# A change to a kernel

A Trainium2 kernel in raw Bass. Each change is traced through the code before it is run; then its result is given, and at the end why.

## The inputs

From the reference program:

~~~python
kernel_name = 'mk_adj_resnorm_d1_adj_r2_10e70f'
_drawn_inputs = setup_inputs
def setup_inputs(seed: int=0):
    np.random.seed(seed)
    _w = jnp.asarray
    def _rec_inputs():
        import jax
        import jax.numpy as jnp
        _gk = jax.random.key(seed)
        x = 7.22e-05 + 1 * jax.random.normal(jax.random.fold_in(_gk, 1), (64, 128, 256), jnp.float32)
        _a = jax.random.bernoulli(jax.random.fold_in(_gk, 2), 0.125, (128, 128))
        _a = jnp.logical_or(_a, jnp.swapaxes(_a, -1, -2))
        _a = jnp.logical_or(_a, jnp.eye(128, dtype=bool))
        _af = _a.astype(jnp.float32)
        _af = _af * jax.random.uniform(jax.random.fold_in(_gk, 3), (128, 128), jnp.float32, 0.05, 0.00390622)
        adj = _af
        return (x, adj)
    x, adj = _rec_inputs()
    def _L0_gnn_setup():
        import jax, jax.numpy as jnp
        import numpy as np
        B, N, D, T = (64, 128, 256, 3)
        def _lin(v, W, b):
            return jnp.einsum('...i,oi->...o', v, W) + b
        key = jax.random.key(seed)
        ks = jax.random.split(key, 12)
        s2 = 1.0 / np.sqrt(2 * D)
        s1 = 1.0 / np.sqrt(D)
        return {'x': jax.random.normal(ks[0], (B, N, D), jnp.float32), 'in_mat': jax.random.uniform(ks[1], (N, N), jnp.float32) / N, 'out_mat': jax.random.uniform(ks[2], (N, N), jnp.float32) / N, 'w3_w': jax.random.normal(ks[3], (D, 2 * D), jnp.float32) * s2, 'w3_b': jnp.zeros((D,), jnp.float32), 'u3_w': jax.random.normal(ks[4], (D, D), jnp.float32) * s1, 'u3_b': jnp.zeros((D,), jnp.float32), 'w4_w': jax.random.normal(ks[5], (D, 2 * D), jnp.float32) * s2, 'w4_b': jnp.zeros((D,), jnp.float32), 'w5_w': jax.random.normal(ks[6], (D, 2 * D), jnp.float32) * s2, 'w5_b': jnp.zeros((D,), jnp.float32), 'u5_w': jax.random.normal(ks[7], (D, D), jnp.float32) * s1, 'u5_b': jnp.zeros((D,), jnp.float32)}
    _L0_gnn_all = _L0_gnn_setup()
    _L0_gnn_in = {k: v for k, v in _L0_gnn_all.items() if k in ('w3_w', 'w3_b', 'u3_w', 'u3_b', 'w4_w', 'w4_b', 'w5_w', 'w5_b', 'u5_w', 'u5_b')}
    del _L0_gnn_all
    return {'x': x, 'adj': adj, 'L0_gnn_w3_w': _L0_gnn_in['w3_w'], 'L0_gnn_w3_b': _L0_gnn_in['w3_b'], 'L0_gnn_u3_w': _L0_gnn_in['u3_w'], 'L0_gnn_u3_b': _L0_gnn_in['u3_b'], 'L0_gnn_w4_w': _L0_gnn_in['w4_w'], 'L0_gnn_w4_b': _L0_gnn_in['w4_b'], 'L0_gnn_w5_w': _L0_gnn_in['w5_w'], 'L0_gnn_w5_b': _L0_gnn_in['w5_b'], 'L0_gnn_u5_w': _L0_gnn_in['u5_w'], 'L0_gnn_u5_b': _L0_gnn_in['u5_b']}
def setup_inputs(seed=0):
    import zlib
    import numpy as np
    out = dict(_drawn_inputs(seed))
    spreads = {'L0_gnn_w3_b': (0.0, 0.442),
     'L0_gnn_u3_b': (0.0, 0.387),
     'L0_gnn_w4_b': (0.0, 0.8),
     'L0_gnn_w5_b': (0.0, 0.1),
     'L0_gnn_u5_b': (0.0, 0.1)}
    factors = {'L0_gnn_w4_w': 3.296}
    for name, (base, spread) in spreads.items():
        noise = np.random.default_rng([zlib.crc32(name.encode()), seed]).standard_normal(out[name].shape)
        drawn = base * np.exp(spread * noise) if base else spread * noise
        out[name] = jnp.asarray(drawn.astype(out[name].dtype))
    for name, factor in factors.items():
        out[name] = (out[name] * factor).astype(out[name].dtype)
    return out
~~~

## The kernel

This version passes the check below. Parts that the changes do not touch are left out, as marked.

~~~python
import math
from contextlib import ExitStack
import concourse.bass as bass
from concourse import mybir
F32 = mybir.dt.float32
F32R = mybir.dt.float32r
ALU = mybir.AluOpType
ACT = mybir.ActivationFunctionType
STEPS = 3
SLOTS = 4
P = 128
EPS = 1e-5
def build(nc, x_rows, first_rows, second_rows, lead, x_cols, w3_t, w4_t, w5_t, u5_t, biases, out_rows):
    N, B, D = out_rows.shape
    ROWS = 512
    GB = ROWS // N
    C = D // P
    HB = GB // 2
    HALF = ROWS // 2
    FR = STEPS * SLOTS
    ROUNDS = B // (GB * SLOTS)
    BLK = 32
    QUADS = P // BLK
    LINE = C * GB * BLK
    WIDE = QUADS * LINE
    DMA = 16
    assert N == P and C == 2 and GB == 4 and ROUNDS * GB * SLOTS == B
    turned_h = [nc.dram_tensor(f"turned_h{k}", [P, QUADS, LINE], F32).ap() for k in range(2)]
    turned_a = nc.dram_tensor("turned_a", [P, QUADS, LINE], F32).ap()
    ctx = ExitStack()
    with ctx:
        def sb(name, shape, dt=F32):
            return ctx.enter_context(nc.sbuf_tensor(name, shape, dt))
        def ps(name):
            return ctx.enter_context(nc.psum_tensor(name, [P, 2, ROWS], F32))
        def sem(name):
            return ctx.enter_context(nc.semaphore(name))
# ... lines 38 to 52 left out
        BZ, BR, BV = range(3)
        xT = [lead_in[:, C * D:].rearrange("p (c r) -> p c r", c=C)]
        xT += [sb(f"xT{q}", [P, C, ROWS]) for q in range(1, SLOTS)]
        hT = [sb(f"hT{q}", [P, C, ROWS]) for q in range(SLOTS)]
        hn = [sb(f"hn{q}", [P, QUADS, C, GB, BLK]) for q in range(SLOTS)]
        stats = [sb(f"stats{q}", [P, GB, 6]) for q in range(SLOTS)]
        meanvar = [sb(f"meanvar{q}", [P, GB, 2]) for q in range(SLOTS)]
        var_eps = [sb(f"var_eps{q}", [P, GB]) for q in range(SLOTS)]
        neg_mean = [sb(f"neg_mean{q}", [P, GB]) for q in range(SLOTS)]
        rstd = [sb(f"rstd{q}", [P, GB]) for q in range(SLOTS)]
        shift = [sb(f"shift{q}", [P, GB]) for q in range(SLOTS)]
        x_in = [sb(f"x_in{k}", [P, QUADS, C, GB, BLK]) for k in range(2)]
# ... lines 65 to 82 left out
        rh_lo = sb("rh_lo", [P, C, ROWS], F32R)
        dz = sb("dz", [P, C, ROWS])
        ps_v, ps_a = ps("ps_v"), ps("ps_a")
        ps_g = [ps(f"ps_g{k}") for k in range(2)]
        def f32(t):
            return t.bitcast(F32)
        def half(t, h):
            return t[:, :, h * HALF:(h + 1) * HALF]
        def by_chunk(bank):
            return bank.rearrange("p (c r) -> p c r", c=C)
        def flat(t):
            return t.rearrange("p f c b i -> p (f c b i)")
        def by_block(t):
            return t[:, :, :].rearrange("p q (x i) -> p q x i", i=BLK)
        def quads_first(t):
            return t[:, :, :].rearrange("p c (b q s) -> p q (c b) s", q=QUADS, s=BLK)
        def by_batch(bank):
            return bank.rearrange("p (b d) -> p b d", b=HB)
# ... lines 101 to 111 left out
        xT_first = [lead_loaded, sem("xT_first1")]
        xh_ready = [sem(f"xh_ready{q}") for q in range(SLOTS)]
        moved = [sem(f"moved{q}") for q in range(SLOTS)]
        stats_ready = [sem(f"stats_ready{q}") for q in range(SLOTS)]
        meanvar_ready = [sem(f"meanvar_ready{q}") for q in range(SLOTS)]
        var_eps_ready = [sem(f"var_eps_ready{q}") for q in range(SLOTS)]
        neg_mean_ready = [sem(f"neg_mean_ready{q}") for q in range(SLOTS)]
        rstd_ready = [sem(f"rstd_ready{q}") for q in range(SLOTS)]
        shift_ready = [sem(f"shift_ready{q}") for q in range(SLOTS)]
        normed = [sem(f"normed{q}") for q in range(SLOTS)]
        hb_ready = sem("hb_ready")
        hb_parked = [sem(f"hb_parked{k}") for k in range(2)]
        rows_second = sem("rows_second")
        adj_hi_ready, adj_lo_ready = sem("adj_hi_ready"), sem("adj_lo_ready")
        hn_hi_ready, hn_lo_ready = sem("hn_hi_ready"), sem("hn_lo_ready")
        ab_ready, ab_parked, a_moved = sem("ab_ready"), sem("ab_parked"), sem("a_moved")
        y_transposed = sem("y_transposed")
        hT_hi_ready = sem("hT_hi_ready")
        hT_lo_ready = sem("hT_lo_ready")
        a_ready = sem("a_ready")
        a_hi_ready = sem("a_hi_ready")
        a_lo_ready = sem("a_lo_ready")
        rpre_ready = sem("rpre_ready")
        r_ready = sem("r_ready")
        zpre_ready = sem("zpre_ready")
        z_ready = sem("z_ready")
        rh_ready = sem("rh_ready")
        rh_hi_ready = sem("rh_hi_ready")
        rh_lo_ready = sem("rh_lo_ready")
        vpre_ready = sem("vpre_ready")
        v_ready = sem("v_ready")
        d_ready = sem("d_ready")
        zd_ready = sem("zd_ready")
        h_ready = sem("h_ready")
        tail_zpre, tail_z, tail_zd, tail_h = sem("tail_zpre"), sem("tail_z"), sem("tail_zd"), sem("tail_h")
        tail_centred_last = sem("tail_centred_last")
        tail_variance = sem("tail_variance")
        tail_normed = [sem(f"tail_normed{b}") for b in range(GB)]
        tail_centred = [sem(f"tail_centred{hf}") for hf in range(2)]
        tail_stored = sem("tail_stored")
        pool_passed, dve_passed = sem("pool_passed"), sem("dve_passed")
        def frames(i, j):
            return FR * i + (j + 1)
        def moves(i, j):
            return QUADS * DMA * (STEPS * i + j // SLOTS + 1)
        def parks(i, j):
            return DMA * (FR // 2 * i + j // 2 + 1)
        def turn(i, q):
            return SLOTS // 2 * i + (q // 2 + 1)
        def split_aggregates(i, j):
            return FR * i + (j - 1)
        def rows_loads(i, q):
            return DMA * (turn(i, q) - 1)
        def after(i, j, n):
            return (i, j + n) if j + n < FR else (i + 1, j + n - FR)
        def xT_loads(i, q):
            return DMA * (i if q == 0 else i + 1)
        def frame_before(i, j):
            return (i, j - 1) if j > 0 else (i - 1, FR - 1)
        def two_before(i, j):
            return (i, j - 2) if j >= 2 else (i - 1, j - 2 + FR)
        def h_of(j):
            return xT[j] if j < SLOTS else hT[j % SLOTS]
        PREPARED = (W4, W5, W3, U5)
        SUMMED = {W4: 1, W5: 2, W3: 4}
        def weight(k):
            return square[k - U3] if k in (U3, U5) else wsum[k]
        def y_bank(q, b):
            if q == SLOTS - 2:
                return by_batch(ps_a[:, b // HB, :])[:, b % HB, :]
            if b < HB:
                return ps_g[0][:, b, 0:D]
            return ps_v[:, b - HB, 0:D]
        block = ctx.enter_context(nc.Block())
        @block.sync
        def _(sp):
            def load_cols(i, q):
                sp.dma_start(xT[q][:, :, :], x_cols[bass.ds(SLOTS * i + q, 1), :, :, :]
                             .rearrange("g p c r -> p (g c) r")).then_inc(xT_loaded[q], DMA)
            def load_rows(i, q):
                sp.dma_start(flat(x_in[q % 2][:, :, :, :, :]),
                             x_rows[bass.ds(SLOTS * i + q, 1), :, :].rearrange("g p x -> p (g x)"))\
                  .then_inc(x_loaded[q % 2], DMA)
            def reload_rows(i, q):
                oi, oq = (i, q - 2) if q >= 2 else (i - 1, q + 2)
                sp.wait_ge(hn_lo_ready, split_aggregates(oi, oq))
                load_rows(i, q)
            def park_h(i, j):
                sp.wait_ge(hb_ready, frames(i, j))
                sp.dma_start(turned_h[j % 2], hb[j % 2][:, :, :]).then_inc(hb_parked[j % 2], DMA)
            def move_h(i, j):
                sp.wait_ge(hb_parked[j % 2], parks(i, j))
                for n in range(QUADS):
                    sp.dma_start(hn[j % SLOTS][n * BLK:(n + 1) * BLK, :, :, :, :].rearrange("r f c b i -> r f (c b i)"),
                                 turned_h[j % 2][:, n, :].rearrange("(f r) x -> r f x", f=QUADS))\
                      .then_inc(moved[j % SLOTS], DMA)
            def park_a(i, j):
                sp.wait_ge(ab_ready, split_aggregates(i, j))
                sp.dma_start(turned_a, ab[:, :, :]).then_inc(ab_parked, DMA)
            def move_a(i, j, first=False):
                sp.wait_ge(ab_parked, DMA * split_aggregates(i, j))
                if not first:
                    sp.wait_ge(a_lo_ready, 2 * frames(*frame_before(i, j)))
                for f in range(QUADS):
                    sp.dma_start(aT[f * BLK:(f + 1) * BLK, :, :],
                                 turned_a[:, f, :].rearrange("(n r) x -> r n x", n=QUADS)).then_inc(a_moved, DMA)
            def store(i, q):
                sp.wait_ge(normed[q], GB * (i + 1))
                sp.dma_start(out_rows[:, bass.ds((SLOTS * i + q) * GB, GB), :],
                             y[q % 2][:, :, :]).then_inc(stored[q % 2], DMA)
# ... lines 222 to 241 left out
            def load_wide(k):
                sp.dma_start(wide[k][:, :, :, :], wide_in[k]).then_inc(w_loaded[k], DMA)
            sp.wait_ge(neg_half_ready, 1)
            sp.dma_start(xT[0][:, 1, :], x_cols[0, :, 1, :]).then_inc(xT_first[1], DMA)
            load_wide(W4)
            sp.dma_start(bias_in[:, :, :], biases).then_inc(bias_loaded, DMA)
# ... lines 248 to 258 left out
            EARLY = SLOTS
            for j in range(1, EARLY):
                frame(0, j, False, False)
            with sp.Fori(1, ROUNDS) as i:
                for j in range(EARLY, FR):
                    frame(i - 1, j, True, True)
                for j in range(EARLY):
                    frame(i, j, True, True)
            last = ROUNDS - 1
            for j in range(EARLY, FR - 1):
                frame(last, j, True, False, second=j + 2 < FR)
            for q in (0, 1, 2):
                store(last, q)
            for hf in range(2):
                for b in range(hf * HB, (hf + 1) * HB):
                    sp.wait_ge(tail_normed[b], 1)
                sp.dma_start(out_rows[:, B - GB + hf * HB:B - GB + (hf + 1) * HB, :],
                             y_tail[:, hf * HB:(hf + 1) * HB, :]).then_inc(tail_stored, DMA)
            sp.wait_ge(stored[0], DMA * (SLOTS // 2 * ROUNDS + 1))
            sp.wait_ge(stored[1], DMA * (SLOTS // 2 * ROUNDS))
            sp.wait_ge(tail_stored, DMA * 2)
        @block.tensor
        def _(pe):
            def product(dst, lhs_hi, lhs_lo, rhs_hi, rhs_lo, first, last):
                nc.tensor.matmul(dst, lhs_lo, rhs_hi, start=first, stop=False, skip_group_check=True)
                nc.tensor.matmul(dst, lhs_hi, rhs_lo, start=False, stop=False, skip_group_check=True)
                return nc.tensor.matmul(dst, lhs_hi, rhs_hi, start=False, stop=last, skip_group_check=True)
            def dense(dst, k, oc, hi, lo, start, stop):
                for kc in range(C):
                    cols = slice(oc * P, (oc + 1) * P)
                    done = product(dst[:, oc, :], wt_hi[k][:, kc, cols], wt_lo[k][:, kc, cols],
                                   hi[:, kc, :], lo[:, kc, :], start and kc == 0, stop and kc == C - 1)
                return done
            def first_aggregate(j):
                pe.wait_ge(rows_second if j == 1 else rows_first, DMA)
                for hf in range(2):
                    bank = by_chunk(ps_a[:, hf, :])
                    for bb in range(HB):
                        b = hf * HB + bb
                        for c in range(C):
                            done = nc.tensor.matmul(bank[:, c, bb * N:(bb + 1) * N],
                                                    x_first[j][:, b, c * P:(c + 1) * P],
                                                    adjT[:, :], start=True, stop=True)
                    done.then_inc(a_ready, 1)
            def aggregate(i, j, first=False):
                pe.wait_ge(hn_hi_ready, split_aggregates(i, j))
                pe.wait_ge(hn_lo_ready, split_aggregates(i, j))
                if first:
                    pe.wait_ge(adj_lo_ready, 1)
                    pe.wait_ge(a_lo_ready, 2 * frames(0, 1))
                else:
                    pe.wait_ge(ab_ready, split_aggregates(*frame_before(i, j)))
                for k in range(2):
                    cols = slice(k * ROWS, (k + 1) * ROWS)
                    product(ps_a[:, k, :], adjT_hi[:, :], adjT_lo[:, :], hn_hi[:, cols], hn_lo[:, cols],
                            True, True).then_inc(a_ready, 1)
            def u_product(i, j):
                pe.wait_ge(hT_hi_ready, C * frames(i, j))
                pe.wait_ge(hT_lo_ready, C * frames(i, j))
                for oc in range(C):
                    dense(ps_g[j % 2], U3, oc, hT_hi, hT_lo, True, False)
            def update_product(i, j, carry):
                if carry or j >= 2:
                    pe.wait_ge(z_ready, C * frames(*two_before(i, j)))
                u_product(i, j)
            def gate_r(i, j):
                pe.wait_ge(a_hi_ready, 2 * frames(i, j))
                pe.wait_ge(a_lo_ready, 2 * frames(i, j))
                for oc in range(C):
                    dense(ps_g[j % 2], W4, oc, aT_hi, aT_lo, False, True).then_inc(rpre_ready, 1)
            def gate_z(i, j):
                for oc in range(C):
                    pe.wait_ge(r_ready, C * frames(i, j) - 1 + oc)
                    dense(ps_g[j % 2], W3, oc, aT_hi, aT_lo, False, True).then_inc(zpre_ready, 1)
            def value(i, j, carry):
                for oc in range(C):
                    if carry or j > 0:
                        pe.wait_ge(d_ready, C * frames(*frame_before(i, j)) - 1 + oc)
                    dense(ps_v, W5, oc, aT_hi, aT_lo, True, False)
            def second_half(i, j, carry):
                gate_r(i, j)
                value(i, j, carry)
                if j < FR - 1:
                    gate_z(i, j)
            def candidate(i, j):
                pe.wait_ge(rh_hi_ready, C * frames(i, j))
                pe.wait_ge(rh_lo_ready, C * frames(i, j))
                for oc in range(C):
                    dense(ps_v, U5, oc, rh_hi, rh_lo, False, True).then_inc(vpre_ready, 1)
            def weight_ready(k):
                pe.wait_ge(wt_hi_ready, PREPARED.index(k) + 1)
                pe.wait_ge(wt_lo_ready, PREPARED.index(k) + 1)
            def part(dst, w, k, oc, kc, state, start, stop):
                return nc.tensor.matmul(dst[:, oc, :], w[k][:, kc, oc * P:(oc + 1) * P], state[:, kc, :],
                                        start=start, stop=stop, skip_group_check=True)
# ... lines 354 to 382 left out
            def keep_warm(n):
                for _ in range(n):
                    nc.tensor.transpose(ps_g[0][:, 0, 0:P], ident[:, :], ident[:, :])
# ... lines 386 to 402 left out
            def frame(i, j, carry):
                second_half(i, j, carry)
                update_product(*after(i, j, 1), carry)
                aggregate(*after(i, j, 2))
                candidate(i, j)
            first_round()
            with nc.Fori(1, ROUNDS, engines=(pe.engine,), hint_back_edge=True) as i:
                update_product(i - 1, FR - 1, True)
                aggregate(i, 0)
# ... lines 412 to 419 left out
                second_half(i, FR - 2, True)
            last = ROUNDS - 1
            candidate(last, FR - 2)
            update_product(last, FR - 1, True)
            gate_r(last, FR - 1)
            def output(q, c, dst):
                for b in range(GB):
                    done = nc.tensor.transpose(by_batch(dst[:, b // HB, :])[:, b % HB, c * P:(c + 1) * P],
                                               hT[q][:, c, b * N:(b + 1) * N], ident[:, :])
                    if c == C - 1 and b % HB == HB - 1:
                        done.then_inc(y_transposed, 1)
            def last_gate_z(oc, hf):
                rows = slice(hf * HALF, (hf + 1) * HALF)
                for kc in range(C):
                    cols = slice(oc * P, (oc + 1) * P)
                    done = product(ps_g[1][:, oc, rows], wt_hi[W3][:, kc, cols], wt_lo[W3][:, kc, cols],
                                   aT_hi[:, kc, rows], aT_lo[:, kc, rows], False, kc == C - 1)
                done.then_inc(tail_zpre, 1)
            def last_output(c):
                for b in range(HB):
                    done = nc.tensor.transpose(y_bank(SLOTS - 1, b)[:, c * P:(c + 1) * P],
                                               hT[SLOTS - 1][:, c, b * N:(b + 1) * N], ident[:, :])
                if c == C - 1:
                    done.then_inc(y_transposed, 1)
            def last_part(source, c, start, stop):
                whole = nc.tensor.matmul(y_bank(SLOTS - 1, HB), source[:, c, HB * N:(HB + 1) * N],
                                         centring[:, (1 - c) * P:(3 - c) * P],
                                         start=start, stop=stop, skip_group_check=True)
                if stop:
                    whole.then_inc(y_transposed, 1)
                done = nc.tensor.matmul(y_bank(SLOTS - 1, GB - 1)[:, c * P:(c + 1) * P],
                                        source[:, c, (GB - 1) * N:GB * N], ident[:, :],
                                        start=start, stop=stop, skip_group_check=True)
                if stop:
                    done.then_inc(y_transposed, 1)
            pe.wait_ge(a_lo_ready, 2 * frames(last, FR - 1))
            for c in range(C):
                pe.wait_ge(h_ready, C * frames(last, FR - 2) - 1 + c)
                output(SLOTS - 2, c, ps_a)
            value(last, FR - 1, True)
            candidate(last, FR - 1)
            pe.wait_ge(r_ready, C * frames(last, FR - 1))
            for hf in range(2):
                for oc in range(C):
                    if hf == 1:
                        pe.wait_ge(tail_z, oc + 1)
                    last_gate_z(oc, hf)
            pe.wait_ge(z_ready, C * frames(last, FR - 2))
            for c in range(C):
                pe.wait_ge(tail_h, c + 1)
                last_output(c)
            pe.wait_ge(d_ready, C * frames(last, FR - 1))
            pe.wait_ge(xh_ready[SLOTS - 1], last + 1)
            pe.wait_ge(centring_ready, 1)
            last_part(xT[SLOTS - 1], C - 1, True, False)
            pe.wait_ge(tail_h, 3)
            last_part(hT[SLOTS - 1], 0, False, False)
            pe.wait_ge(tail_zd, 2 * C)
            last_part(dz, C - 1, False, True)
        @block.scalar
        def _(act):
            def first_a_high(j, hf):
                act.wait_ge(a_ready, 2 * frames(0, j) - 1 + hf)
                nc.scalar.copy(half(aT_hi, hf), by_chunk(ps_a[:, hf, :])).then_inc(a_hi_ready, 1)
            def a_high(i, j):
                act.wait_ge(a_moved, QUADS * DMA * split_aggregates(i, j))
                nc.scalar.copy(quads_first(aT_hi), by_block(aT)).then_inc(a_hi_ready, 2)
            def hn_high(i, j):
                if j < SLOTS:
                    act.wait_ge(x_loaded[j % 2], rows_loads(i, j))
                    src = x_in[j % 2]
                else:
                    act.wait_ge(moved[j % SLOTS], moves(i, j - SLOTS))
                    src = hn[j % SLOTS]
                nc.scalar.copy(hn_hi[:, :], flat(src[:, :, :, :, :])).then_inc(hn_hi_ready, 1)
            def h_high(i, j, c, first=False):
                if first:
                    act.wait_ge(xT_first[c], DMA)
                elif j < SLOTS:
                    act.wait_ge(xT_loaded[j], xT_loads(i, j))
                else:
                    act.wait_ge(h_ready, C * frames(i, j - SLOTS) - 1 + c)
                nc.scalar.copy(hT_hi[:, c, :], h_of(j)[:, c, :]).then_inc(hT_hi_ready, 1)
            def tanh_v(i, j):
                for oc in range(C):
                    act.wait_ge(vpre_ready, C * frames(i, j) - 1 + oc)
                    nc.scalar.activation(ps_v[:, oc, :], ps_v[:, oc, :], ACT.Tanh,
                                         bias=bias[:, BV, oc:oc + 1]).then_inc(v_ready, 1)
            def normalise(i, q):
                act.wait_ge(shift_ready[q], i + 1)
                act.wait_ge(stored[q % 2], DMA * turn(i, q))
                for b in range(GB):
                    nc.scalar.activation(y[q % 2][:, b, :].rearrange("p (c f i) -> p f c i", c=C, f=QUADS),
                                         hn[q][:, :, :, b, :], ACT.Identity, bias=shift[q][:, b:b + 1],
                                         scale=rstd[q][:, b:b + 1]).then_inc(normed[q], 1)
                act.wait_ge(normed[q], GB * (i + 1))
                act.dma_start(out_rows[:, bass.ds((SLOTS * i + q) * GB, GB), :],
                              y[q % 2][:, :, :]).then_inc(stored[q % 2], DMA)
# ... lines 518 to 555 left out
            def weight_high(k):
                if k in SUMMED:
                    act.wait_ge(wsum_ready, SUMMED[k])
                else:
                    act.wait_ge(w_loaded[k], DMA)
                nc.scalar.copy(wt_hi[k][:, :, :], weight(k)[:, :, :]).then_inc(wt_hi_ready, 1)
# ... lines 562 to 573 left out
            for j in range(1, FR - 2):
                frame(0, j, False, (0, j + 1), (0, j + 2))
            with act.Fori(1, ROUNDS) as i:
                frame(i - 1, FR - 2, True, (i - 1, FR - 1), (i, 0))
                frame(i - 1, FR - 1, True, (i, 0), (i, 1))
                for j in range(FR - 2):
                    frame(i, j, True, (i, j + 1), (i, j + 2))
            last = ROUNDS - 1
            frame(last, FR - 2, True, (last, FR - 1), None)
            j = FR - 1
            def scale(q, b):
                act.wait_ge(shift_ready[q], ROUNDS)
                if b == 0:
                    act.wait_ge(stored[q % 2], DMA * turn(last, q))
                if q == SLOTS - 2:
                    nc.scalar.activation(y[q % 2][:, b, :], y_bank(q, b), ACT.Identity, bias=shift[q][:, b:b + 1],
                                         scale=rstd[q][:, b:b + 1]).then_inc(normed[q], 1)
                else:
                    nc.scalar.activation(y[q % 2][:, b, :].rearrange("p (c f i) -> p f c i", c=C, f=QUADS),
                                         hn[q][:, :, :, b, :], ACT.Identity, bias=shift[q][:, b:b + 1],
                                         scale=rstd[q][:, b:b + 1]).then_inc(normed[q], 1)
            def last_tanh(frame_of, oc):
                act.wait_ge(vpre_ready, C * frames(last, frame_of) - 1 + oc)
                nc.scalar.activation(ps_v[:, oc, :], ps_v[:, oc, :], ACT.Tanh,
                                     bias=bias[:, BV, oc:oc + 1]).then_inc(v_ready, 1)
            tanh_v(last, j - 1)
            for oc in range(C):
                scale(0, oc)
                act.wait_ge(rpre_ready, C * frames(last, j) - 1 + oc)
                nc.scalar.activation(r_sb[:, oc, :], ps_g[1][:, oc, :], ACT.Sigmoid,
                                     bias=bias[:, BR, oc:oc + 1]).then_inc(r_ready, 1)
            scale(0, 2)
            for oc in range(C):
                act.wait_ge(rh_ready, C * frames(last, j) - 1 + oc)
                nc.scalar.copy(rh_hi[:, oc, :], rh[:, oc, :]).then_inc(rh_hi_ready, 1)
            scale(0, 3)
            for b in range(HB):
                scale(1, b)
            last_tanh(j, 0)
            last_tanh(j, 1)
            for hf in range(2):
                for oc in range(C):
                    rows = slice(hf * HALF, (hf + 1) * HALF)
                    act.wait_ge(tail_zpre, C * hf + oc + 1)
                    nc.scalar.activation(z[1][:, oc, rows], ps_g[1][:, oc, rows], ACT.Sigmoid,
                                         bias=bias[:, BZ, oc:oc + 1]).then_inc(tail_z, 1)
                if hf == 0:
                    scale(2, 0)
            for b in range(1, GB):
                scale(2, b)
            q = SLOTS - 1
            def centre(b):
                act.wait_ge(neg_mean_ready[q], last + 1 + b // HB)
                nc.scalar.activation(y_tail[:, b, :], y_bank(q, b), ACT.Identity,
                                     bias=neg_mean[q][:, b:b + 1]).then_inc(tail_centred[b // HB], 1)
            def scale_centred(b):
                act.wait_ge(rstd_ready[q], last + 1 + b // HB)
                act.wait_ge(tail_centred[b // HB], 1)
                nc.scalar.activation(y_tail[:, b, :], y_tail[:, b, :], ACT.Identity,
                                     scale=rstd[q][:, b:b + 1]).then_inc(tail_normed[b], 1)
            act.wait_ge(y_transposed, 4)
            nc.scalar.activation(y_tail[:, HB, :], y_bank(q, HB), ACT.Square, scale=1.0 / math.sqrt(D),
                                 accum_out=meanvar[q][:, HB, 1:2]).then_inc(tail_variance, 1)
            centre(0)
            scale_centred(0)
            act.wait_ge(rstd_ready[q], last + 2)
            act.wait_ge(tail_variance, 1)
            nc.scalar.activation(y_tail[:, HB, :], y_bank(q, HB), ACT.Identity,
                                 scale=rstd[q][:, HB:HB + 1]).then_inc(tail_normed[HB], 1)
        @block.vector
        def _(dve):
            def statistics(i, q):
                dve.wait_ge(moved[q], moves(i, FR - SLOTS + q))
                for b in range(GB):
                    nc.vector.bn_stats(stats[q][:, b, :], hn[q][:, :, :, b, :]).then_inc(stats_ready[q], 1)
                dve.wait_ge(stats_ready[q], GB * (i + 1))
                dve.sem_inc(dve_passed, 1)
                for b in range(GB):
                    nc.vector.bn_aggr(meanvar[q][:, b, :], stats[q][:, b, :]).then_inc(meanvar_ready[q], 1)
            def transpose_blocks(i, j, again):
                dve.wait_ge(h_ready, C * frames(i, j))
                if again:
                    bi, bj = (i, j - 2) if j >= 2 else (i - 1, j - 2 + FR)
                    dve.wait_ge(moved[bj % SLOTS], moves(bi, bj))
                nc.vector.transpose(by_block(hb[j % 2]), quads_first(hT[j % SLOTS])).then_inc(hb_ready, 1)
            def transpose_a(i, j, first=False):
                dve.wait_ge(a_ready, 2 * frames(i, j))
                if not first:
                    dve.wait_ge(a_moved, QUADS * DMA * split_aggregates(*frame_before(i, j)))
                nc.vector.transpose(ab[:, :, :].rearrange("p q x -> p (q x)"),
                                    ps_a[:, :, :].rearrange("p k x -> p (k x)")).then_inc(ab_ready, 1)
            def first_a_low(j, hf):
                dve.wait_ge(a_hi_ready, 2 * frames(0, j) - 1 + hf)
                nc.vector.tensor_tensor(half(aT_lo, hf), by_chunk(ps_a[:, hf, :]), f32(half(aT_hi, hf)),
                                        ALU.subtract).then_inc(a_lo_ready, 1)
            def a_low(i, j):
                dve.wait_ge(a_hi_ready, 2 * frames(i, j))
                nc.vector.tensor_tensor(quads_first(aT_lo), by_block(aT), f32(quads_first(aT_hi)),
                                        ALU.subtract).then_inc(a_lo_ready, 2)
            def hn_low(i, j):
                dve.wait_ge(hn_hi_ready, split_aggregates(i, j))
                src = x_in[j % 2] if j < SLOTS else hn[j % SLOTS]
                nc.vector.tensor_tensor(hn_lo[:, :], flat(src[:, :, :, :, :]), f32(hn_hi[:, :]),
                                        ALU.subtract).then_inc(hn_lo_ready, 1)
            def add_x(i, j):
                q = j % SLOTS
                dve.wait_ge(h_ready, C * frames(i, j))
                nc.vector.tensor_tensor(xT[q][:, :, :], xT[q][:, :, :], hT[q][:, :, :],
                                        ALU.add).then_inc(xh_ready[q], 1)
            def v_minus_h(i, j, c):
                dve.wait_ge(v_ready, C * frames(i, j) - 1 + c)
                nc.vector.tensor_tensor(dz[:, c, :], ps_v[:, c, :], h_of(j)[:, c, :],
                                        ALU.subtract).then_inc(d_ready, 1)
            def times_z(i, j, c):
                dve.wait_ge(d_ready, C * frames(i, j) - 1 + c)
                nc.vector.tensor_tensor(dz[:, c, :], dz[:, c, :], z[j % 2][:, c, :],
                                        ALU.mult).then_inc(zd_ready, 1)
            def new_h(i, j, c):
                dve.wait_ge(zd_ready, C * frames(i, j) - 1 + c)
                base = h_of(j)
                if j >= FR - SLOTS:
                    base = xT[j % SLOTS]
                    dve.wait_ge(xh_ready[j % SLOTS], i + 1)
                nc.vector.tensor_tensor(hT[j % SLOTS][:, c, :], dz[:, c, :], base[:, c, :],
                                        ALU.add).then_inc(h_ready, 1)
            def times_r(i, j, c):
                dve.wait_ge(r_ready, C * frames(i, j) - 1 + c)
                nc.vector.tensor_tensor(rh[:, c, :], r_sb[:, c, :], h_of(j)[:, c, :],
                                        ALU.mult).then_inc(rh_ready, 1)
            def rh_low(i, j, c):
                dve.wait_ge(rh_hi_ready, C * frames(i, j) - 1 + c)
                nc.vector.tensor_tensor(rh_lo[:, c, :], rh[:, c, :], f32(rh_hi[:, c, :]),
                                        ALU.subtract).then_inc(rh_lo_ready, 1)
            def h_low(i, j, c):
                dve.wait_ge(hT_hi_ready, C * frames(i, j) - 1 + c)
                nc.vector.tensor_tensor(hT_lo[:, c, :], h_of(j)[:, c, :], f32(hT_hi[:, c, :]),
                                        ALU.subtract).then_inc(hT_lo_ready, 1)
            def frame(i, j, carry, following, second, first=False, final=False):
                before = carry or j > 0
# ... lines 713 to 736 left out
                if first:
# ... lines 738 to 741 left out
                    nc.vector.tensor_tensor(adjT_lo[:, :], adjT[:, :], f32(adjT_hi[:, :]),
                                            ALU.subtract).then_inc(adj_lo_ready, 1)
                    for hf in range(2):
                        first_a_low(1, hf)
# ... lines 746 to 762 left out
            def sum_halves(k):
                dve.wait_ge(w_loaded[k], DMA)
                nc.vector.tensor_tensor(wsum[k][:, :, :], wide[k][:, 0, :, :], wide[k][:, 1, :, :],
                                        ALU.add).then_inc(wsum_ready, 1)
            def subtract_r():
                dve.wait_ge(wsum_ready, SUMMED[W3] - 1)
                nc.vector.tensor_tensor(wsum[W3][:, :, :], wsum[W3][:, :, :], wsum[W4][:, :, :],
                                        ALU.subtract).then_inc(wsum_ready, 1)
            def weight_low(k):
                dve.wait_ge(wt_hi_ready, PREPARED.index(k) + 1)
                nc.vector.tensor_tensor(wt_lo[k][:, :, :], weight(k)[:, :, :], f32(wt_hi[k][:, :, :]),
                                        ALU.subtract).then_inc(wt_lo_ready, 1)
            dve.wait_ge(lead_loaded, DMA)
            nc.vector.tensor_copy(wt_hi[U3][:, :, :], square[0][:, :, :]).then_inc(u3_hi_ready, 1)
            dve.wait_ge(u3_hi_ready, 1)
            nc.vector.tensor_tensor(wt_lo[U3][:, :, :], square[0][:, :, :], f32(wt_hi[U3][:, :, :]),
                                    ALU.subtract).then_inc(u3_lo_ready, 1)
            h_low(0, 0, 0)
            sum_halves(W4)
# ... lines 782 to 786 left out
            for b, (l, r) in ((BZ, (0, 1)), (BR, (2, 1)), (BV, (3, 4))):
                nc.vector.tensor_tensor(bias[:, b, :], bias_in[:, l, :], bias_in[:, r, :],
                                        ALU.add).then_inc(bias_ready, 1)
            sum_halves(W5)
            sum_halves(W3)
# ... lines 792 to 794 left out
            for j in range(1, FR - 2):
                frame(0, j, False, (0, j + 1), (0, j + 2))
            with dve.Fori(1, ROUNDS) as i:
                frame(i - 1, FR - 2, True, (i - 1, FR - 1), (i, 0))
                frame(i - 1, FR - 1, True, (i, 0), (i, 1))
                for j in range(FR - 2):
                    frame(i, j, True, (i, j + 1), (i, j + 2))
            last = ROUNDS - 1
            frame(last, FR - 2, True, (last, FR - 1), None, final=True)
            j = FR - 1
# ... lines 805 to 808 left out
            times_z(last, j - 1, 1)
            new_h(last, j - 1, 1)
            def row_stats(q, b):
                nc.vector.bn_stats(stats[q][:, b, :], hn[q][:, :, :, b, :]).then_inc(stats_ready[q], 1)
            def last_aggr(q, batches):
                for b in batches:
                    nc.vector.bn_aggr(meanvar[q][:, b, :], stats[q][:, b, :]).then_inc(meanvar_ready[q], 1)
            def row_of_bank(q, b):
                nc.vector.bn_stats(stats[q][:, b, :], y_bank(q, b)).then_inc(stats_ready[q], 1)
            def bank_stats(q, hf):
                dve.wait_ge(y_transposed, 2 * (q - (SLOTS - 2)) + hf + 1)
                for b in range(hf * HB, (hf + 1) * HB):
                    row_of_bank(q, b)
            def bank_aggr(q, hf):
                dve.wait_ge(stats_ready[q], GB * last + HB * (hf + 1))
                last_aggr(q, range(hf * HB, (hf + 1) * HB))
            dve.wait_ge(moved[1], moves(last, FR - SLOTS + 1))
            for b in range(GB - 1):
                row_stats(1, b)
            times_r(last, j, 0)
            row_stats(1, GB - 1)
            dve.wait_ge(stats_ready[1], GB * ROUNDS)
            last_aggr(1, range(GB))
            times_r(last, j, 1)
            rh_low(last, j, 0)
            rh_low(last, j, 1)
            for hf in range(2):
                bank_stats(SLOTS - 2, hf)
            for hf in range(2):
                bank_aggr(SLOTS - 2, hf)
            def minus_h(c, rows, done):
                dve.wait_ge(v_ready, C * frames(last, j) - 1 + c)
                nc.vector.tensor_tensor(dz[:, c, rows], ps_v[:, c, rows], hT[SLOTS - 1][:, c, rows],
                                        ALU.subtract).then_inc(done, 1)
            def last_times_z(c, hf):
                rows = slice(hf * HALF, (hf + 1) * HALF)
                dve.wait_ge(tail_z, C * hf + c + 1)
                nc.vector.tensor_tensor(dz[:, c, rows], dz[:, c, rows], z[1][:, c, rows], ALU.mult).then_inc(tail_zd, 1)
            def add_base(c, hf=0):
                rows = slice(hf * HALF, (hf + 1) * HALF)
                dve.wait_ge(tail_zd, C * hf + c + 1)
                dve.wait_ge(xh_ready[SLOTS - 1], last + 1)
                nc.vector.tensor_tensor(hT[SLOTS - 1][:, c, rows], dz[:, c, rows], xT[SLOTS - 1][:, c, rows],
                                        ALU.add).then_inc(tail_h, 1)
            dve.wait_ge(rstd_ready[1], ROUNDS)
            dve.wait_ge(stored[1], DMA * turn(last, 1))
            for b in range(HB, GB):
                nc.vector.tensor_scalar(y[1][:, b, :].rearrange("p (c f i) -> p f c i", c=C, f=QUADS),
                                        hn[1][:, :, :, b, :], meanvar[1][:, b, 0:1], rstd[1][:, b:b + 1],
                                        ALU.subtract, ALU.mult).then_inc(normed[1], 1)
            minus_h(0, slice(0, ROWS), d_ready)
            minus_h(1, slice(0, ROWS), d_ready)
            dve.wait_ge(d_ready, C * frames(last, j) - 1)
            last_times_z(0, 0)
            add_base(0)
            dve.wait_ge(d_ready, C * frames(last, j))
            last_times_z(1, 0)
            add_base(1)
            last_times_z(0, 1)
            add_base(0, 1)
            last_times_z(1, 1)
            q = SLOTS - 1
            dve.wait_ge(y_transposed, 3)
            row_of_bank(q, 0)
            row_of_bank(q, 1)
            for hf in range(2):
                part = slice(hf * HB, (hf + 1) * HB)
                if hf == 0:
                    bank_aggr(q, hf)
                    dve.wait_ge(meanvar_ready[q], GB * last + HB)
                else:
                    dve.wait_ge(y_transposed, 5)
                    row_of_bank(q, GB - 1)
                    dve.wait_ge(stats_ready[q], GB * ROUNDS - 1)
                    last_aggr(q, (GB - 1,))
                    dve.wait_ge(meanvar_ready[q], GB * ROUNDS - 1)
                    dve.wait_ge(tail_variance, 1)
                nc.vector.tensor_scalar(var_eps[q][:, part], meanvar[q][:, part, 1], EPS, None,
                                        ALU.add).then_inc(var_eps_ready[q], 1)
            dve.wait_ge(rstd_ready[q], last + 1)
            nc.vector.tensor_scalar(y_tail[:, 1, :], y_bank(q, 1), meanvar[q][:, 1, 0:1], rstd[q][:, 1:2],
                                    ALU.subtract, ALU.mult).then_inc(tail_normed[1], 1)
            nc.vector.tensor_scalar(y_tail[:, 3, :], y_bank(q, 3), meanvar[q][:, 3, 0:1], None,
                                    ALU.subtract).then_inc(tail_centred_last, 1)
            dve.wait_ge(tail_centred_last, 1)
            dve.wait_ge(rstd_ready[q], last + 2)
            nc.vector.tensor_scalar(y_tail[:, 3, :], y_tail[:, 3, :], rstd[q][:, 3:4], None,
                                    ALU.mult).then_inc(tail_normed[3], 1)
        @block.gpsimd
        def _(pool):
            def scale_and_shift(i, q, part=slice(0, GB), nth=1, in_loop=True):
                pool.wait_ge(meanvar_ready[q], GB * i + part.stop)
                if in_loop:
                    pool.sem_inc(pool_passed, 1)
                nc.gpsimd.tensor_scalar(var_eps[q][:, part], meanvar[q][:, part, 1], EPS, None,
                                        ALU.add).then_inc(var_eps_ready[q], 1)
                nc.gpsimd.tensor_scalar(neg_mean[q][:, part], meanvar[q][:, part, 0], -1.0, None,
                                        ALU.mult).then_inc(neg_mean_ready[q], 1)
                pool.wait_ge(var_eps_ready[q], i + nth)
                nc.gpsimd.tensor_tensor(rstd[q][:, part], var_eps[q][:, part], neg_half[:, part],
                                        ALU.pow).then_inc(rstd_ready[q], 1)
                pool.wait_ge(rstd_ready[q], i + nth)
                pool.wait_ge(neg_mean_ready[q], i + nth)
                nc.gpsimd.tensor_tensor(shift[q][:, part], neg_mean[q][:, part], rstd[q][:, part],
                                        ALU.mult).then_inc(shift_ready[q], 1)
            nc.gpsimd.memset(ident[:, :], 0.0).then_inc(ident_zero, 1)
            pool.wait_ge(ident_zero, 1)
            nc.gpsimd.affine_select(out=ident[:, :], in_=ident[:, :], compare_op=ALU.not_equal, fill=1.0,
                                    base=0, pattern=[[-1, P]], channel_multiplier=1).then_inc(ident_ready, 1)
            nc.gpsimd.memset(neg_half[:, :], -0.5).then_inc(neg_half_ready, 1)
            pool.wait_ge(neg_half_ready, 1)
            nc.gpsimd.memset(centring[:, :], -1.0 / D).then_inc(centring_filled, 1)
            pool.wait_ge(centring_filled, 1)
            nc.gpsimd.affine_select(out=centring[:, P:2 * P], in_=centring[:, P:2 * P], compare_op=ALU.not_equal,
                                    fill=1.0 - 1.0 / D, base=0, pattern=[[-1, P]],
                                    channel_multiplier=1).then_inc(centring_ready, 1)
            with pool.Fori(1, ROUNDS) as i:
                for q in range(SLOTS):
                    scale_and_shift(i - 1, q)
            last = ROUNDS - 1
            for q in (0, 1, 2):
                scale_and_shift(last, q, in_loop=False)
            q = SLOTS - 1
            for hf in range(2):
                part = slice(hf * HB, (hf + 1) * HB)
                if hf == 0:
                    pool.wait_ge(meanvar_ready[q], GB * last + HB)
                    nc.gpsimd.tensor_scalar(neg_mean[q][:, part], meanvar[q][:, part, 0], -1.0, None,
                                            ALU.mult).then_inc(neg_mean_ready[q], 1)
                pool.wait_ge(var_eps_ready[q], last + hf + 1)
                nc.gpsimd.tensor_tensor(rstd[q][:, part], var_eps[q][:, part], neg_half[:, part],
                                        ALU.pow).then_inc(rstd_ready[q], 1)
def kernel(**inputs):
    import numpy as np
    import concourse.bacc as bacc
    from concourse.bass_utils import run_bass_kernel_spmd
    x, adj = np.asarray(inputs["x"]), np.asarray(inputs["adj"])
    B, N, D = x.shape
    C, GB, QUADS, BLK = D // P, 4, 4, 32
    def w(name):
        return np.asarray(inputs[f"L0_gnn_{name}_w"])
    def features_first(a, parts):
        return a.T.reshape(parts, C, P, D).transpose(2, 0, 1, 3)
    bias_names = ("w3", "u3", "w4", "w5", "u5")
    laid = {
        "x_rows": x.reshape(B // GB, GB, N, C, QUADS, BLK).transpose(0, 2, 4, 3, 1, 5).reshape(B // GB, N, GB * D),
        "first_rows": np.concatenate([x[0:GB].transpose(1, 0, 2).reshape(N, GB * D), adj.T], axis=1),
        "second_rows": x[GB:2 * GB].transpose(1, 0, 2),
        "lead": np.concatenate([features_first(w("u3"), 1).reshape(P, C * D),
                                x[0:GB].reshape(GB * N, C, P)[:, 0, :].T], axis=1),
        "x_cols": x.reshape(B // GB, GB * N, C, P).transpose(0, 3, 2, 1),
        "w3_t": features_first(w("w3"), 2),
        "w4_t": features_first(w("w4"), 2),
        "w5_t": features_first(w("w5"), 2),
# ... lines 963 to 967 left out
    for name, a in laid.items():
        a = np.ascontiguousarray(a)
        arrays[f"in_{name}"] = a
        args.append(nc.dram_tensor(f"in_{name}", a.shape, mybir.dt.from_np(a.dtype), kind="ExternalInput").ap())
    args.append(nc.dram_tensor("out", (N, B, D), F32, kind="ExternalOutput").ap())
# ... lines 973 to 976 left out
~~~

## The check

Each version is built for the chip and then run in the instruction-level simulator with its race detector on. The run must end, and the outputs must be finite and agree with the reference within bounds. A version can fail by a data race, a semaphore race, a deadlock, NaN or inf, wrong values, a read of memory that it has not written, or a refusal by the build. The simulator fills memory that was never written with NaN and refuses most reads of bytes that still belong to an earlier tile.

## Change 1, to the kernel above

~~~diff
--- before.py
+++ after.py
@@ -145,7 +145,7 @@
         h_ready = sem("h_ready")
         tail_zpre, tail_z, tail_zd, tail_h = sem("tail_zpre"), sem("tail_z"), sem("tail_zd"), sem("tail_h")
         tail_centred_last = sem("tail_centred_last")
-        tail_variance = sem("tail_variance")
+        tail_variance, tail_h_late = sem("tail_variance"), sem("tail_h_late")
         tail_normed = [sem(f"tail_normed{b}") for b in range(GB)]
         tail_centred = [sem(f"tail_centred{hf}") for hf in range(2)]
         tail_stored = sem("tail_stored")
@@ -472,7 +472,7 @@
             pe.wait_ge(xh_ready[SLOTS - 1], last + 1)
             pe.wait_ge(centring_ready, 1)
             last_part(xT[SLOTS - 1], C - 1, True, False)
-            pe.wait_ge(tail_h, 3)
+            pe.wait_ge(tail_h_late, 1)
             last_part(hT[SLOTS - 1], 0, False, False)
             pe.wait_ge(tail_zd, 2 * C)
             last_part(dz, C - 1, False, True)
@@ -619,7 +619,7 @@
                                          bias=bias[:, BZ, oc:oc + 1]).then_inc(tail_z, 1)
                 if hf == 0:
                     scale(2, 0)
-            for b in range(1, GB):
+            for b in range(HB, GB):
                 scale(2, b)
             q = SLOTS - 1
             def centre(b):
@@ -836,6 +836,11 @@
                 bank_stats(SLOTS - 2, hf)
             for hf in range(2):
                 bank_aggr(SLOTS - 2, hf)
+            def scale_from_bank(q, b):
+                dve.wait_ge(rstd_ready[q], ROUNDS)
+                dve.wait_ge(normed[q], GB * last + b)
+                nc.vector.tensor_scalar(y[q % 2][:, b, :], y_bank(q, b), meanvar[q][:, b, 0:1], rstd[q][:, b:b + 1],
+                                        ALU.subtract, ALU.mult).then_inc(normed[q], 1)
             def minus_h(c, rows, done):
                 dve.wait_ge(v_ready, C * frames(last, j) - 1 + c)
                 nc.vector.tensor_tensor(dz[:, c, rows], ps_v[:, c, rows], hT[SLOTS - 1][:, c, rows],
@@ -844,12 +849,12 @@
                 rows = slice(hf * HALF, (hf + 1) * HALF)
                 dve.wait_ge(tail_z, C * hf + c + 1)
                 nc.vector.tensor_tensor(dz[:, c, rows], dz[:, c, rows], z[1][:, c, rows], ALU.mult).then_inc(tail_zd, 1)
-            def add_base(c, hf=0):
+            def add_base(c, hf):
                 rows = slice(hf * HALF, (hf + 1) * HALF)
                 dve.wait_ge(tail_zd, C * hf + c + 1)
                 dve.wait_ge(xh_ready[SLOTS - 1], last + 1)
                 nc.vector.tensor_tensor(hT[SLOTS - 1][:, c, rows], dz[:, c, rows], xT[SLOTS - 1][:, c, rows],
-                                        ALU.add).then_inc(tail_h, 1)
+                                        ALU.add).then_inc(tail_h_late, 1)
             dve.wait_ge(rstd_ready[1], ROUNDS)
             dve.wait_ge(stored[1], DMA * turn(last, 1))
             for b in range(HB, GB):
@@ -860,10 +865,9 @@
             minus_h(1, slice(0, ROWS), d_ready)
             dve.wait_ge(d_ready, C * frames(last, j) - 1)
             last_times_z(0, 0)
-            add_base(0)
             dve.wait_ge(d_ready, C * frames(last, j))
             last_times_z(1, 0)
-            add_base(1)
+            scale_from_bank(2, 1)
             last_times_z(0, 1)
             add_base(0, 1)
             last_times_z(1, 1)
@@ -929,6 +933,13 @@
             for q in (0, 1, 2):
                 scale_and_shift(last, q, in_loop=False)
             q = SLOTS - 1
+            rows = slice(0, HALF)
+            pool.wait_ge(xh_ready[q], ROUNDS)
+            for c in range(C):
+                pool.wait_ge(d_ready, C * FR * ROUNDS - 1 + c)
+                pool.wait_ge(tail_zd, c + 1)
+                nc.gpsimd.tensor_tensor(hT[q][:, c, rows], dz[:, c, rows], xT[q][:, c, rows],
+                                        ALU.add).then_inc(tail_h, 1)
             for hf in range(2):
                 part = slice(hf * HB, (hf + 1) * HB)
                 if hf == 0:
~~~

### Trace

1. The hunks in order:
 - A new semaphore `tail_h_late` is made.
 - PE waits `tail_h_late` 1 in place of `tail_h` 3, before `last_part(hT[SLOTS - 1], 0, ...)`.
 - ACT drops `scale(2, 1)`: y[0] batch 1, ps_a bank 0, one increment of `normed[2]`.
 - DVE defines `scale_from_bank`: it reads ps_a, meanvar and rstd, and writes y[0].
 - `add_base` loses its default and increments `tail_h_late`.
 - DVE drops `add_base(0)` and `add_base(1)`, and calls `scale_from_bank(2, 1)` after `last_times_z(1, 0)`.
 - Pool, after its third tail `scale_and_shift`, computes hT[3][:, c, 0:256] for c = 0, 1 and increments `tail_h`.

2. Numbers. B = 64, GB = 4 and SLOTS = 4 give ROUNDS = 4 and last = 3. FR = 12, so frames(3, 11) = 48. `C * FR * ROUNDS - 1 + c` is 95 and 96, and DVE's own waits `C * frames(last, j) - 1` and `C * frames(last, j)` are also 95 and 96. The closing `minus_h` calls give exactly those two increments, in order c = 0, c = 1.

3. Does Pool read finished dz? `tail_zd` is raised only by `last_times_z`, in order (0,0), (1,0), (0,1), (1,1), giving 1, 2, 3, 4. Pool waits 1 for dz[:, 0, 0:256] and 2 for dz[:, 1, 0:256], each the increment of the instruction that wrote those bytes. DVE may meanwhile write dz[:, 1, 0:256], dz[:, 0, 256:512] or dz[:, 1, 256:512]. None overlaps the slice Pool is reading. No later DVE instruction rewrites the first halves.

4. Does Pool overwrite hT[3] while a reader is live? `minus_h(c)` reads all of hT[3][:, c, :] and increments `d_ready`; Pool waits 95 before c = 0 and 96 before c = 1. For c = 0, `last_times_z(0, 0)` can precede DVE's observation of `minus_h(1)`, but that one reads chunk 1 only. Older readers are `times_r(last, 11, c)`, seen complete through `rh_ready`, ACT's `rh_hi` copy and `rh_low`'s wait. The U3 split of frame 11 (`h_high`, `h_low`) is waited for by PE in `u_product`, which precedes the candidate, tanh and `v_ready` that `minus_h` waits on. `add_x` for slot 3 read hT[3] and is covered by `pool.wait_ge(xh_ready[q], ROUNDS)`, whose target 4 equals last + 1. The slot's last block transpose fed the moved rows used by the last aggregate, so it lies upstream too.

5. Is xT[3] final for Pool? The same `xh_ready[3]` wait covers DVE's sum, and that sum followed the load. PE also reads xT[3], which is read against read.

6. PE's consumers. `last_output(c)` waits `tail_h` c + 1 and reads hT[3][:, c, 0:256] for batches 0 and 1. These are the bytes of Pool's increment c + 1. The only `tail_h` incrementer is now Pool, so no other increment can meet the wait. `last_part(hT[3], 0)` reads columns 256:512 of chunk 0, written by `add_base(0, 1)`, which alone raises `tail_h_late` to 1. Was anything else carried by `tail_h` 3? The banks written there are ps_v 0 and 1, whose last readers `minus_h` are covered by PE's own `d_ready` 96 wait, kept in place. The dz part waits `tail_zd` 4.

7. Waits removed from DVE along with `add_base(0)` and `add_base(1)`: `tail_zd` 1, `tail_zd` 2 and `xh_ready[3]`. The next dz instruction, `last_times_z(0, 1)`, reads the second half made by `minus_h(0)`, waited at 95 and 96. `add_base(0, 1)` waits `tail_zd` 3 and `xh_ready[3]` itself. `last_times_z(1, 1)` is covered by the wait at 96. Nothing else relied on them.

8. `scale_from_bank(2, 1)` and PSUM. `y_bank(2, 1)` is the second half of ps_a bank 0. ACT's `scale(2, 0)` reads the same bank and quadrants, and the Trainium skill's PSUM page makes two engines on one bank and quadrant a collision, reads included. DVE waits `normed[2]` at 4*3 + 1 = 13. The first 12 increments come from earlier rounds and the thirteenth from `scale(2, 0)` on completion, so bank 0 is free of ACT. ACT's next uses are ps_g[1] and, with `scale(2, 2)` and `scale(2, 3)`, ps_a bank 1. ACT never returns to bank 0. PE writes ps_a for the last time in `output`, which `bank_stats` already waited out through `y_transposed`.

9. Can a different increment meet that wait? ACT's fourteenth and later increments follow `scale(2, 0)` on the FIFO ACT queue, and DVE's own follows the wait. Value 13 therefore always implies `scale(2, 0)`. The DVE and ACT increments after it are unordered, but SP's `store(last, 2)` waits for 16, the sum of all: 12 + 1 + 1 + 2. No intermediate value is waited for elsewhere.

10. Is y[0] free for DVE? `scale(2, 0)` waits `stored[0]` for the slot 0 store before running, and its increment is what DVE waits for, so the order carries over. DVE writes batch 1 only; ACT writes 0, 2 and 3. meanvar[2] and rstd[2] are final: `rstd_ready[2]` at 4 follows Pool's wait on all of slot 2's `meanvar_ready`, so the same-engine read of meanvar as a pointer scalar is not stale. The formula (x - mean) * rstd equals x * rstd + shift.

11. Cycle check. DVE at `scale_from_bank` needs Pool's slot 2 chain and ACT's `scale(2, 0)`. Pool's chain comes before its new block and needs only `bank_aggr`, already issued. `scale(2, 0)` needs `tail_zpre` 2, `shift_ready[2]` and the slot 0 store; PE's first-half gate does not wait on DVE's tail. PE's second half needs `tail_z`, given before `scale(2, 0)`. Pool's new block needs `tail_zd` 2, issued ahead of DVE's blocking wait. Its later neg_mean and rstd for slot 3 need `last_output`, which needs Pool's `tail_h`, already given. No cycle.

12. Legality. Pool's operands are three fp32 SBUF slices on the same partitions, with no PSUM. DVE's `tensor_scalar` has one PSUM tensor input, two fp32 pointer scalars and an SBUF output, the form of the printed `y_tail` line for batch 1. Contention for the shared port costs time only. `add_base` is called only with both arguments. One more semaphore is small beside the 256 on the core, of which some are reserved; lines 101 to 111, frame and first_round are left out, and nothing printed there depends on the changed names.

13. Weighing. No fault was found. The riskiest new access is DVE's read of ps_a bank 0 beside ACT, closed by `dve.wait_ge(normed[q], GB * last + b)`. Next is Pool's write over hT[3], closed by the `d_ready` waits at 95 and 96. The forecast is a pass, the remaining doubt being how strictly the detector treats mixed increments of `normed[2]`.

Verdict before the run: it passes the check (chance of passing: 90 in 100).

### Result

The version passed the check.

## Why change 1 passed

A near version failed with a data race:

~~~text
PsumBankConflict: PSUM bank conflict (core 0): DVE READ(ps_a) and the earlier Activation READ(ps_a) both use PSUM bank 2, partitions 0-31, and nothing orders them: the earlier instruction is Activation instruction #651 and engine DVE is only synchronized with Activation instructions through #650.
Prior Instruction I-3524 : ACT Activation wait:S[stored0]>=128 out=[dt.float32@y0_set:[[1024, 128], [1, 256]]] in=[dt.float32@ps_a_set:[[1024, 128], [1, 256]], dt.float32@shift2_set:[[4, 128], [1, 1]], dt.float32@rstd2_set:[[4, 128], [1, 1]], 0] func=ActivationFunctionType.Identity  update:S[normed2]++1
[cut]
~~~

From that version to this one:

~~~diff
--- before.py
+++ after.py
@@ -839,4 +839,5 @@
             def scale_from_bank(q, b):
                 dve.wait_ge(rstd_ready[q], ROUNDS)
+                dve.wait_ge(normed[q], GB * last + b)
                 nc.vector.tensor_scalar(y[q % 2][:, b, :], y_bank(q, b), meanvar[q][:, b, 0:1], rstd[q][:, b:b + 1],
                                         ALU.subtract, ALU.mult).then_inc(normed[q], 1)
~~~

The easiest place to break was the DVE read added by `scale_from_bank(2, 1)`. `y_bank(2, 1)` and `y_bank(2, 0)` both return halves of `ps_a[:, 0, :]`. Dropping `scale(2, 1)` from ACT therefore leaves two engines reading one bank. The Trainium skill's PSUM page counts a ScalarE read with a VectorE read on one bank and quadrant as a collision, even at disjoint columns.

`dve.wait_ge(normed[q], GB * last + b)` closes this. It waits for 4*3 + 1 = 13: twelve increments from earlier rounds and one from `scale(2, 0)` on completion. ACT's later `scale(2, 2)` and `scale(2, 3)` use the other bank of ps_a.

The near version lacked only that line. Its message names Activation instruction #651, I-3524, waiting `S[stored0]>=128` and updating `normed2`. That is `scale(2, 0)`, since turn(3, 2) = 8 and 16*8 = 128. DVE was synchronized only through #650, likely the sigmoid whose `tail_z` DVE had already awaited. `rstd_ready[2]` orders Pool's work and not ACT's read.

The moved addition on Pool is ordered by `xh_ready[3]` at 4, `d_ready` at 95 and 96, and `tail_zd` at 1 and 2. PE's remaining wait has its own semaphore, `tail_h_late`. In the kernel before the change, ACT alone scaled both batches, in queue order.

On a chip. No chip run of this version is shown, and a pass in the simulator leaves that open.

The trace in hindsight. The forecast was right. Step 8 decided it: it placed both batches in ps_a bank 0, applied the read-with-read collision rule and closed it with `normed[2]` at 13. Step 9 showed that no other increment can supply the thirteenth. Step 11 is too broad where it says that PE's first-half gate does not wait on DVE's tail: on PE's queue it follows `candidate(last, FR - 1)`, which waits for the `rh_lo_ready` increments of DVE's tail. Those `rh_low` calls come before `scale_from_bank(2, 1)`, so the finding of no cycle stands. The doubt about mixed ACT and DVE increments of `normed[2]` is settled for the detector: it accepted them. Step 12 set aside the left-out lines, frame and first_round unseen; the pass shows no fault there in the simulator.

To carry over. When one of several reads of a PSUM bank moves to another engine, check that it is ordered, for example by a completion wait, before or after each read left behind on the same bank and quadrant, even when the columns are disjoint and both sides only read.
